# Last tile's expert sum: even DVE/ACT split for every tile, with two weighed banks summed on the tensor engine and a reworked final merge

A Trainium2 kernel in raw Bass, reviewed for correctness before it was run.

## The reference

~~~python
import numpy as np
import jax
import jax.numpy as jnp
def _softmax(x, axis=-1):
    return jax.nn.softmax(x, axis=axis)
def _gelu(x):
    return jax.nn.gelu(x, approximate=True)
def _silu(x):
    return jax.nn.silu(x)
def _sigmoid(x):
    return jax.nn.sigmoid(x)
def _layernorm(x, axis=-1, eps=1e-05):
    m = jnp.mean(x, axis=axis, keepdims=True)
    v = jnp.var(x, axis=axis, keepdims=True)
    return (x - m) / jnp.sqrt(v + eps)
def _scatter_add(tgt, idx, src, axis=0):
    return tgt.at[idx].add(src)
def _segment_sum(src, seg, n):
    return jax.ops.segment_sum(src, seg, n)
kernel_name = 'mk_xattn_ffn_d1_seqx_r8_95a137'
def setup_inputs(seed: int=0):
    np.random.seed(seed)
    _w = jnp.asarray
    def _rec_inputs():
        import jax
        import jax.numpy as jnp
        _rk = jax.random.key(seed)
        x = -0.0002928 + 1 * jax.random.normal(jax.random.fold_in(_rk, 1), (4, 256, 128), jnp.float32)
        _lenS = 256 - jax.random.randint(jax.random.fold_in(_rk, 7), (4,), 0, max(1, 256 // 4) + 1, jnp.int32)
        _lenS2 = 64 - jax.random.randint(jax.random.fold_in(_rk, 8), (4,), 0, max(1, 64 // 4) + 1, jnp.int32)
        _ctx_1024P = jax.random.normal(jax.random.fold_in(_rk, 11), (4, 16, 128), jnp.float32)
        _ctx_1024c = jax.random.dirichlet(jax.random.fold_in(_rk, 511), 0.3 * jnp.ones((16,), jnp.float32), (4, 64))
        _ctx_1024t = jnp.einsum('bsk,bkd->bsd', _ctx_1024c, _ctx_1024P)
        _ctx_1024t = _ctx_1024t * jax.lax.rsqrt(jnp.mean(jnp.square(_ctx_1024t)) + 1e-12) * 0.953939
        ctx_1024 = -1.39393e-06 + 0.999914 * (_ctx_1024t + 0.3 * jax.random.normal(jax.random.fold_in(_rk, 611), (4, 64, 128), jnp.float32))
        return (x, ctx_1024)
    x, ctx_1024 = _rec_inputs()
    def _L0_xattn_setup():
        import jax, jax.numpy as jnp
        import numpy as np
        HEADS = 16
        DIM_HEAD = 64
        QUERY_DIM = 128
        INNER = HEADS * DIM_HEAD
        SCALE = DIM_HEAD ** (-0.5)
        key = jax.random.key(seed)
        ks = jax.random.split(key, 6)
        B, N, M = (2, 256, 256)
        x = jax.random.normal(ks[0], (B, N, QUERY_DIM), dtype=jnp.float32)
        context = jax.random.normal(ks[1], (B, M, QUERY_DIM), dtype=jnp.float32)
        s = QUERY_DIM ** (-0.5)
        Wq = jax.random.normal(ks[2], (QUERY_DIM, INNER), dtype=jnp.float32) * s
        Wk = jax.random.normal(ks[3], (QUERY_DIM, INNER), dtype=jnp.float32) * s
        Wv = jax.random.normal(ks[4], (QUERY_DIM, INNER), dtype=jnp.float32) * s
        Wo = jax.random.normal(ks[5], (INNER, QUERY_DIM), dtype=jnp.float32) * INNER ** (-0.5)
        return {'x': x, 'context': context, 'Wq': Wq, 'Wk': Wk, 'Wv': Wv, 'Wo': Wo}
    _L0_xattn_all = _L0_xattn_setup()
    _L0_xattn_in = {k: v for k, v in _L0_xattn_all.items() if k in ('Wq', 'Wk', 'Wv', 'Wo')}
    del _L0_xattn_all
    def _L0_ffn_setup():
        import jax, jax.numpy as jnp
        import numpy as np
        TOP_K = 2
        key = jax.random.key(seed)
        k1, k2, k3 = jax.random.split(key, 3)
        B, S, H, E, D = (4, 128, 128, 32, 128)
        x = jax.random.normal(k1, (B, S, H), dtype=jnp.float32)
        router_w = jax.random.normal(k2, (E, H), dtype=jnp.float32) * (1.0 / np.sqrt(H))
        bound = float(np.sqrt(6.0 / ((1.0 + 0.01 ** 2) * H)))
        expert_weights = jax.random.uniform(k3, (E, H, D), dtype=jnp.float32, minval=-bound, maxval=bound)
        return {'x': x, 'router_w': router_w, 'expert_weights': expert_weights}
    _L0_ffn_all = _L0_ffn_setup()
    _L0_ffn_in = {k: v for k, v in _L0_ffn_all.items() if k in ('router_w', 'expert_weights')}
    del _L0_ffn_all
    return {'x': x, 'ctx_1024': ctx_1024, 'L0_xattn_Wq': _L0_xattn_in['Wq'], 'L0_xattn_Wk': _L0_xattn_in['Wk'], 'L0_xattn_Wv': _L0_xattn_in['Wv'], 'L0_xattn_Wo': _L0_xattn_in['Wo'], 'L0_ffn_router_w': _L0_ffn_in['router_w'], 'L0_ffn_expert_weights': _L0_ffn_in['expert_weights']}
def reference(x, ctx_1024, L0_xattn_Wq, L0_xattn_Wk, L0_xattn_Wv, L0_xattn_Wo, L0_ffn_router_w, L0_ffn_expert_weights):
    import jax
    import jax.numpy as jnp
    def _L0_xattn_ref(x, context, Wq, Wk, Wv, Wo):
        import jax, jax.numpy as jnp
        import numpy as np
        HEADS = 16
        DIM_HEAD = 64
        QUERY_DIM = 128
        INNER = HEADS * DIM_HEAD
        SCALE = DIM_HEAD ** (-0.5)
        B, N, _ = x.shape
        M = context.shape[1]
        q = (x @ Wq).reshape(B, N, HEADS, DIM_HEAD)
        k = (context @ Wk).reshape(B, M, HEADS, DIM_HEAD)
        v = (context @ Wv).reshape(B, M, HEADS, DIM_HEAD)
        sim = jnp.einsum('bihd,bjhd->bhij', q, k) * SCALE
        attn = jax.nn.softmax(sim, axis=-1)
        out = jnp.einsum('bhij,bjhd->bihd', attn, v)
        out = out.reshape(B, N, INNER)
        return out @ Wo
    def _L0_ffn_ref(x, router_w, expert_weights):
        import jax, jax.numpy as jnp
        import numpy as np
        TOP_K = 2
        B, S, H = x.shape
        E = router_w.shape[0]
        T = B * S
        logits = jnp.einsum('bsh,eh->bse', x, router_w)
        rw = jax.nn.softmax(logits, axis=-1).reshape(T, E)
        x_flat = x.reshape(T, H)
        vals, idx = jax.lax.top_k(rw, TOP_K)
        w_masked = jnp.zeros_like(rw).at[jnp.arange(T)[:, None], idx].set(vals)
        def body(acc, we):
            w_e, W_e = we
            return (acc + x_flat * w_e[:, None] @ W_e, None)
        out_flat, _ = jax.lax.scan(body, jnp.zeros((T, H), dtype=x.dtype), (w_masked.T, expert_weights))
        return out_flat.reshape(B, S, H)
    x = x + _L0_xattn_ref(_layernorm(x, axis=-1), ctx_1024, L0_xattn_Wq, L0_xattn_Wk, L0_xattn_Wv, L0_xattn_Wo)
    x = x + _L0_ffn_ref(_layernorm(x, axis=-1), L0_ffn_router_w, L0_ffn_expert_weights)
    return x
_drawn_inputs = setup_inputs
def setup_inputs(seed=0):
    import zlib
    import numpy as np
    out = dict(_drawn_inputs(seed))
    spreads = {}
    factors = {}
    for name, (base, spread) in spreads.items():
        noise = np.random.default_rng([zlib.crc32(name.encode()), seed]).standard_normal(out[name].shape)
        drawn = base * np.exp(spread * noise) if base else spread * noise
        out[name] = jnp.asarray(drawn.astype(out[name].dtype))
    for name, factor in factors.items():
        out[name] = (out[name] * factor).astype(out[name].dtype)
    return out
~~~

## The kernel before

This version passed the check below.

Parts that the change does not touch are left out, as marked.

~~~python
from contextlib import ExitStack
import numpy as np
import concourse.bass as bass
from concourse import mybir
F32 = mybir.dt.float32
F32R = mybir.dt.float32r
U32 = mybir.dt.uint32
ALU = mybir.AluOpType
ACT = mybir.ActivationFunctionType
AX = mybir.AxisListType
P = 128
B, N, D = 4, 256, 128
M = 64
H, DH = 16, 64
E = 32
NT = B * N // P
TB = N // P
C = H * DH // P
BANK = 512
EB = BANK // D
EC = E // EB
EPS = 1e-5
WARM_UP = 8
SCALE = DH ** -0.5
DVE_CHUNKS = (1, 3, 5, 7)
ND, NA = len(DVE_CHUNKS), EC - len(DVE_CHUNKS)
DVE_MERGED = 3
LAST_DVE_CHUNKS = (1, 3, 5, 6, 7)
FB = 4
LAG = 3
FILLS = [(what, b, half) for what, b in (("K", 0), ("G", 0), ("V", 0), ("U", 0),
                                         ("K", 2), ("G", 1), ("V", 2), ("U", 1),
                                         ("G", 2), ("U", 2), ("G", 3), ("U", 3)) for half in range(2)]
assert len(FILLS) == LAG * EC and len(FILLS) % FB == 0
def dve_fills(n):
    return sum(what != "U" for what, _, _ in FILLS[:n])
def filled(what, b):
    return FILLS.index((what, b, 1)) + 1
def build(nc, x, xT, ctxT, wk, wqT, wv, wo, rwT, we, ident_d, sel_d, iota_d, out):
    with ExitStack() as ctx:
        def sb(name, shape, dt=F32):
            return ctx.enter_context(nc.sbuf_tensor(name, shape, dt))
        def sem(name):
            return ctx.enter_context(nc.semaphore(name))
        x_in = sb("x_in", [P, NT, D])
        ctx_t = sb("ctx_t", [P, B, M])
        wk_sb = sb("wk_sb", [P, H * DH])
        wq_sb = sb("wq_sb", [P, C, P])
        wv_sb = sb("wv_sb", [P, H * DH])
        wo_sb = sb("wo_sb", [P, C, D])
        rw_sb = sb("rw_sb", [P, E])
        we_sb = sb("we_sb", [P, E * D])
        we_hi = sb("we_hi", [P, E * D], F32R)
        we_lo = sb("we_lo", [P, E * D], F32R)
        ident = sb("ident", [P, P])
        sel_in = sb("sel_in", [2 * H, H * M])
        sel = sb("sel", [2 * H, H * M], F32R)
        iota = sb("iota", [P, E])
        warm = sb("warm", [P, 1])
        zeros = sb("zeros", [P, P])
        kt_bd = sb("kt_bd", [P, C, B, 2 * M])
# ... lines 62 to 99 left out
        wt = sb("wt", [P, 2, E])
        acc = sb("acc", [P, 2, 2, D])
        abuf = [w[:, n * BANK:(n + 1) * BANK] for w in (wk_sb, wv_sb) for n in range(2)]
        pacc = sb("pacc", [P, 2, BANK])
        pfold = sb("pfold", [P, 2 * D])
        psum2 = sb("psum2", [P, 2, D])
        o_sb = x_in
        xin_t = x1
        sim = ctx.enter_context(nc.psum_tensor("sim", [P, 2 * BANK], F32))
        attn_ps, misc_ps, *slot_ps = [
            ctx.enter_context(nc.psum_tensor(n, [P, BANK], F32))
            for n in ("attn_ps", "misc_ps", *(f"slot{n}_ps" for n in range(FB)))]
        maxT_ps = misc_ps[0:2 * H, 0:P]
        xnT_ps = misc_ps[:, P:2 * P]
        av_ps = misc_ps[:, 2 * P:3 * P]
        logits_ps = misc_ps[:, 3 * P:3 * P + E]
        ld = {n: sem(f"ld_{n}") for n in ("ctx", "wk0", "wk1", "wq0", "wq1", "x0", "x1", "xT0", "xT1", "ident", "sel",
                                          "iota", "wv", "wo", "rw", "we0", "we1", "we2", "we3")}
        out_stored = sem("out_stored")
# ... lines 119 to 139 left out
        nmaxT_copied = sem("nmaxT_copied")
        shifted = sem("shifted")
        exp_done = sem("exp_done")
        sum_done = sem("sum_done")
        rsum_ready = sem("rsum_ready")
        norm_done = sem("norm_done")
        attnT_ready = sem("attnT_ready")
        attnT_copied = sem("attnT_copied")
        av_ready = sem("av_ready")
        x1_done = sem("x1_done")
        stats2 = sem("stats2")
        ve2_ready = sem("ve2_ready")
        rstd2_ready = sem("rstd2_ready")
        xn_ready = sem("xn_ready")
        xnT_ready = sem("xnT_ready")
        xt_ready = sem("xt_ready")
        xt_hi_ready = sem("xt_hi_ready")
        xt_split = sem("xt_split")
        logits_ready = sem("logits_ready")
        logits_copied = sem("logits_copied")
        top_done = sem("top_done")
        ntop_ready = sem("ntop_ready")
        idx_done = sem("idx_done")
        m1_done = sem("m1_done")
        m12_done = sem("m12_done")
        el_ready = sem("el_ready")
        er_done = sem("er_done")
        w_ready = sem("w_ready")
        ffn_ready = sem("ffn_ready")
        acc_step = sem("acc_step")
        act_weighed = sem("act_weighed")
        pool_added = sem("pool_added")
        folded = sem("folded")
        acc_merged = sem("acc_merged")
        o_ready = sem("o_ready")
        block = ctx.enter_context(nc.Block())
        def of_dve(j, c):
            return c in (DVE_CHUNKS if j < NT - 1 else LAST_DVE_CHUNKS)
        def in_dve(k):
            return sum(of_dve(n // EC, n % EC) for n in range(k))
        def in_act(k):
            return k - in_dve(k)
        def centre_wq(engine, wait_ge, n):
            w = slice(n * C // 2, (n + 1) * C // 2)
            wait_ge(wq_mean_done, n + 1)
            engine.tensor_tensor(wq_sb[:, w, :], wq_sb[:, w, :],
                                 wq_mean[:, w].unsqueeze(2).broadcast_to([P, C // 2, D]),
                                 ALU.subtract).then_inc(wq_ready[n], 1)
        def steps():
            for i in range(NT + LAG):
                yield (i, *(0 <= i - d < NT for d in (0, 1, 2, LAG)))
        @block.sync
        def _(sp):
            sp.dma_start(ctx_t[:, :, :], ctxT).then_inc(ld["ctx"], 16)
            for n in range(2):
                w = slice(n * C // 2, (n + 1) * C // 2)
                sp.dma_start(wq_sb[:, w, :], wqT[:, w, :]).then_inc(ld[f"wq{n}"], 16)
                if n == 0:
                    w = slice(H * DH // 2, H * DH)
                    sp.dma_start(wk_sb[:, w], wk[:, w]).then_inc(ld["wk1"], 16)
            sp.dma_start(xin_t[:, 0:4, :], xT[:, 0:4, :]).then_inc(ld["xT0"], 16)
            sp.dma_start(x_in[:, 0:4, :], x[:, 0:4, :]).then_inc(ld["x0"], 16)
            sp.dma_start(wv_sb[:, :], wv).then_inc(ld["wv"], 16)
            sp.dma_start(wo_sb[:, :, :], wo).then_inc(ld["wo"], 16)
            sp.dma_start(ident[:, :], ident_d).then_inc(ld["ident"], 16)
            sp.dma_start(sel_in[:, :], sel_d).then_inc(ld["sel"], 16)
            sp.dma_start(xin_t[:, 4:8, :], xT[:, 4:8, :]).then_inc(ld["xT1"], 16)
            sp.dma_start(x_in[:, 4:8, :], x[:, 4:8, :]).then_inc(ld["x1"], 16)
            sp.dma_start(iota[:, :], iota_d).then_inc(ld["iota"], 16)
            sp.dma_start(rw_sb[:, :], rwT).then_inc(ld["rw"], 16)
            for n in range(4):
                w = slice(n * E * D // 4, (n + 1) * E * D // 4)
                sp.dma_start(we_sb[:, w], we[:, w]).then_inc(ld[f"we{n}"], 16)
            for j in range(NT):
                sp.wait_ge(o_ready, j + 1)
                sp.dma_start(out[:, j, :], o_sb[:, j, :]).then_inc(out_stored, 16)
            sp.wait_ge(out_stored, 16 * NT)
        @block.tensor
        def _(pe):
            def fill(n):
                what, b, half = FILLS[n]
                ps = slot_ps[n % FB]
                if n >= FB:
                    pe.wait_ge(fill_act, n - FB + 1)
                    pe.wait_ge(fill_dve, dve_fills(n - FB + 1))
                if what == "K" and b == 0:
                    if half == 0:
                        pe.wait_ge(ld["ctx"], 16)
                    pe.wait_ge(ld[f"wk{half}"], 16)
                if what == "G":
                    n = FILLS.index(("K", b // 2 * 2, half)) + 1
                    pe.wait_ge(fill_act, n)
                    pe.wait_ge(fill_dve, dve_fills(n))
                if what == "G" and b == 0:
                    pe.wait_ge(wq_ready[half], 1)
                if what == "V" and b == 0 and half == 0:
                    pe.wait_ge(ld["wv"], 16)
                if what == "U":
                    n = FILLS.index(("V", b // 2 * 2, half)) + 1
                    pe.wait_ge(fill_act, n)
                    pe.wait_ge(fill_dve, dve_fills(n))
                if what == "U" and b == 0:
                    pe.wait_ge(ld["wo"], 16)
                for q in range(4):
                    c = 4 * half + q
                    if what in "KV":
                        w = wk_sb if what == "K" else wv_sb
                        lhs, rhs = w[:, c * P:(c + 1) * P], ctx_t[:, b:b + 2, :]
                    elif what == "G":
                        lhs, rhs = wq_sb[:, c, :], kt_bd[:, c, b, :]
                    else:
                        lhs, rhs = vt_bd[:, c, b, :], wo_sb[:, c, :]
                    mm = nc.tensor.matmul(ps[:, q * P:(q + 1) * P], lhs, rhs, start=True, stop=True)
                mm.then_inc(fill_ready, 1)
            def scores(i):
                b = i // TB
# ... lines 256 to 261 left out
                for s in range(2):
                    w = slice(s * BANK, (s + 1) * BANK)
                    nc.tensor.matmul(sim[:, w], xin_hi[:, i, :], g_hi[:, b, w], start=True, stop=False)
                    nc.tensor.matmul(sim[:, w], xin_hi[:, i, :], g_lo[:, b, w], start=False, stop=False)
                    mm = nc.tensor.matmul(sim[:, w], xin_lo[:, i, :], g_hi[:, b, w], start=False, stop=True)
                mm.then_inc(sim_ready, 1)
            def turn_max(i):
                pe.wait_ge(nmax_ready, i + 1)
                if i == 0:
                    pe.wait_ge(ld["ident"], 16)
                if i >= 2:
                    pe.wait_ge(logits_copied, i - 1)
                nc.tensor.transpose(maxT_ps, nmax_hl[:, i % 2, :].bitcast(F32), ident[:, :]).then_inc(nmaxT_ready, 1)
            def subtract_max(i):
                pe.wait_ge(nmaxT_copied, i + 1)
                if i == 0:
                    pe.wait_ge(sel_ready, 1)
                for s in range(2):
                    w = slice(s * BANK, (s + 1) * BANK)
                    mm = nc.tensor.matmul(sim[:, w], nmaxT[:, i % 2, :], sel[:, w], start=False, stop=True,
                                          skip_group_check=True)
                mm.then_inc(shifted, 1)
            def turn_attn(i, half):
                if half == 0:
# ... lines 286 to 288 left out
                for q in range(4):
                    c = 4 * half + q
                    mm = nc.tensor.transpose(attn_ps[:, q * P:(q + 1) * P],
                                             prob[:, i % 2, 2 * c:2 * c + 2, :], ident[:, :])
                mm.then_inc(attnT_ready, 1)
            def attend(i):
                pe.wait_ge(attnT_copied, 2 * i + 2)
                if i:
                    pe.wait_ge(x1_done, i)
                if i % TB == 0:
                    pe.wait_ge(fill_act, filled("U", i // TB))
                for c in range(C):
                    mm = nc.tensor.matmul(av_ps, at[:, i % 2, c, :], u_sb[:, i // TB, c, :],
                                          start=(c == 0), stop=(c == C - 1))
                mm.then_inc(av_ready, 1)
            def turn_xn(i):
                pe.wait_ge(xn_ready, i + 1)
                if i + 1 < NT:
                    pe.wait_ge(nmaxT_copied, i + 2)
                if i:
                    pe.wait_ge(logits_copied, i)
                nc.tensor.transpose(xnT_ps, xn[:, i % 2, :], ident[:, :]).then_inc(xnT_ready, 1)
            def router(i):
                pe.wait_ge(xt_hi_ready, i + 1)
                if i == 0:
                    pe.wait_ge(ld["rw"], 16)
                nc.tensor.matmul(logits_ps, xt[:, i % 2, :], rw_sb[:, :], start=True, stop=True).then_inc(logits_ready, 1)
            def slot(i, c):
                if i < LAG:
                    return fill(EC * i + c)
                j = i - LAG
                if j >= NT:
                    return
                k = EC * j + c
                if c == 0:
                    pe.wait_ge(xt_split, j + 1)
                if k < EC and k % 2 == 0:
                    pe.wait_ge(we_lo_ready, k // 2 + 1)
                if k < FB:
                    n = len(FILLS) - FB + k + 1
                    pe.wait_ge(fill_act, n)
                    pe.wait_ge(fill_dve, dve_fills(n))
                elif of_dve((k - FB) // EC, (k - FB) % EC):
                    pe.wait_ge(acc_step, EB * in_dve(k - FB + 1))
                else:
                    pe.wait_ge(act_weighed, in_act(k - FB + 1))
                o = slot_ps[k % FB][:, :]
                w = slice(c * BANK, (c + 1) * BANK)
                nc.tensor.matmul(o, xt_hi[:, j % 2, :], we_hi[:, w], start=True, stop=False)
                nc.tensor.matmul(o, xt_hi[:, j % 2, :], we_lo[:, w], start=False, stop=False)
                nc.tensor.matmul(o, xt_lo[:, j % 2, :], we_hi[:, w], start=False,
                                 stop=True).then_inc(ffn_ready, 1)
            for i, tile0, tile1, tile2, experts in steps():
                if i == 0:
                    pe.wait_ge(zeros_ready, 1)
                    for _ in range(WARM_UP):
                        nc.tensor.matmul(slot_ps[0][:, 0:P], zeros[:, :], zeros[:, :], start=True, stop=True)
                    slot(0, 0)
                    slot(0, 1)
                    slot(0, 2)
                    slot(0, 3)
                    slot(0, 4)
                    slot(0, 5)
                    scores(0)
                    slot(0, 6)
                    slot(0, 7)
                    turn_max(0)
                    continue
                if i == 1:
                    slot(1, 0)
                    subtract_max(0)
                    slot(1, 1)
                    slot(1, 2)
                    scores(1)
                    slot(1, 3)
                    slot(1, 4)
                    turn_attn(0, 0)
                    turn_max(1)
                    slot(1, 5)
                    turn_attn(0, 1)
                    subtract_max(1)
                    slot(1, 6)
                    attend(0)
                    slot(1, 7)
                    continue
                if i == 2:
# ... lines 375 to 382 left out
                    slot(2, 4)
                    turn_attn(1, 1)
                    turn_max(2)
                    slot(2, 5)
                    subtract_max(2)
                    attend(1)
                    slot(2, 6)
                    slot(2, 7)
                    continue
                slot(i, 0)
                if tile0:
                    scores(i)
                if tile2:
                    turn_xn(i - 2)
                slot(i, 1)
                if tile1:
                    turn_attn(i - 1, 0)
                if tile2:
                    router(i - 2)
                slot(i, 2)
                if tile1:
                    turn_attn(i - 1, 1)
                if tile0:
                    turn_max(i)
                slot(i, 3)
                slot(i, 4)
                if tile0:
                    subtract_max(i)
                if tile1:
                    attend(i - 1)
                slot(i, 5)
                slot(i, 6)
                slot(i, 7)
        @block.vector
        def _(dve):
            def mean_wq(n):
                w = slice(n * C // 2, (n + 1) * C // 2)
                dve.wait_ge(ld[f"wq{n}"], 16)
                nc.vector.tensor_reduce(wq_sum[:, w], wq_sb[:, w, :], AX.X, ALU.add).then_inc(wq_summed, 1)
                dve.wait_ge(wq_summed, n + 1)
                nc.vector.tensor_scalar(wq_mean[:, w], wq_sum[:, w], 1.0 / D, None, ALU.mult).then_inc(wq_mean_done, 1)
            def variance_1(q):
                dve.wait_ge(ld[f"x{q}"], 16)
                for t in range(4 * q, 4 * q + 4):
                    nc.vector.bn_stats(st1[:, t, :], x_in[:, t, :]).then_inc(stats1, 1)
                for t in range(4 * q, 4 * q + 4):
                    dve.wait_ge(stats1, 4 * q + t + 1)
                    nc.vector.bn_aggr(mv1[:, t, :], st1[:, t, :]).then_inc(stats1, 1)
                dve.wait_ge(stats1, 8 * q + 8)
                nc.vector.tensor_scalar(ve1[:, 4 * q:4 * q + 4], mv1[:, 4 * q:4 * q + 4, 1], EPS, SCALE ** -2,
                                        ALU.add, ALU.mult).then_inc(ve1_ready, 1)
            def rest_x(q):
                dve.wait_ge(xin_hi_ready, q + 1)
                t = slice(4 * q, 4 * q + 4)
                nc.vector.tensor_tensor(xin_lo[:, t, :], xin_t[:, t, :], xin_hi[:, t, :].bitcast(F32),
                                        ALU.subtract).then_inc(xin_lo_ready, 1)
            def max_of(i):
                dve.wait_ge(sim_ready, i + 1)
                nc.vector.tensor_reduce(nmax[:, i % 2, :], sim[:, :].rearrange("p (h k) -> p h k", h=H),
                                        AX.X, ALU.max, negate=True).then_inc(nmax_done, 1)
            def max_hi(i):
                dve.wait_ge(nmax_done, i + 1)
                if i >= 2:
                    dve.wait_ge(nmaxT_ready, i - 1)
                nc.vector.tensor_copy(nmax_hl[:, i % 2, 0:H], nmax[:, i % 2, :]).then_inc(nmax_hi_done, 1)
            def max_lo(i):
                dve.wait_ge(nmax_hi_done, i + 1)
                nc.vector.tensor_tensor(nmax_hl[:, i % 2, H:2 * H], nmax[:, i % 2, :],
                                        nmax_hl[:, i % 2, 0:H].bitcast(F32), ALU.subtract).then_inc(nmax_ready, 1)
            def sum_of(i):
                dve.wait_ge(exp_done, i + 1)
                nc.vector.tensor_reduce(psum_h[:, i % 2, :], prob[:, i % 2, :, :], AX.X, ALU.add).then_inc(sum_done, 1)
            def sum_inverse(i):
                dve.wait_ge(sum_done, i + 1)
# ... lines 457 to 459 left out
            def residual(i):
                dve.wait_ge(av_ready, i + 1)
                nc.vector.tensor_tensor(x1[:, i, :], av_ps, x_in[:, i, :], ALU.add).then_inc(x1_done, 1)
            def stats_2(i):
                dve.wait_ge(x1_done, i + 1)
# ... lines 465 to 468 left out
            def variance_2(i):
                dve.wait_ge(stats2, 2 * i + 2)
                nc.vector.tensor_scalar(ve2[:, i:i + 1], mv2[:, i, 1:2], EPS, None, ALU.add).then_inc(ve2_ready, 1)
            def apply_norm_2(i):
                dve.wait_ge(rstd2_ready, i + 1)
# ... lines 474 to 477 left out
            def rest_xt(i):
                dve.wait_ge(xt_hi_ready, i + 1)
                if i >= 2:
                    dve.wait_ge(ffn_ready, EC * (i - 1))
                nc.vector.tensor_tensor(xt_lo[:, i % 2, :], xt[:, i % 2, :], xt_hi[:, i % 2, :].bitcast(F32),
                                        ALU.subtract).then_inc(xt_split, 1)
            def top_values(i):
                dve.wait_ge(logits_copied, i + 1)
                nc.vector.max(top8[:, i % 2, :], lg[:, i % 2, :]).then_inc(top_done, 1)
            def minus_top(i):
                dve.wait_ge(top_done, i + 1)
                nc.vector.tensor_scalar(ntop[:, i % 2, :], top8[:, i % 2, 0:1], -1.0, None, ALU.mult).then_inc(ntop_ready, 1)
            def top_places(i):
                nc.vector.max_index(idx8[:, i % 2, :], top8[:, i % 2, :], lg[:, i % 2, :]).then_inc(idx_done, 1)
            def mask_first(i):
                dve.wait_ge(idx_done, i + 1)
                nc.vector.tensor_scalar(m1[:, i % 2, :], iota[:, :], idx8[:, i % 2, 0:1], None,
                                        ALU.is_equal).then_inc(m1_done, 1)
            def mask_both(i):
                dve.wait_ge(m1_done, i + 1)
                nc.vector.scalar_tensor_tensor(m12[:, i % 2, :], iota[:, :], idx8[:, i % 2, 1:2], m1[:, i % 2, :],
                                               ALU.is_equal, ALU.add).then_inc(m12_done, 1)
            def weight_scale(i):
                dve.wait_ge(el_ready, i + 1)
                nc.vector.reciprocal(er[:, i % 2, :], es[:, i % 2, :]).then_inc(er_done, 1)
            def weights(i):
                p = i % 2
                dve.wait_ge(er_done, i + 1)
                dve.wait_ge(m12_done, i + 1)
                if i >= 2:
                    dve.wait_ge(act_weighed, NA * (i - 1))
                nc.vector.scalar_tensor_tensor(wt[:, p, :], el[:, p, :], er[:, p, 0:1], m12[:, p, :],
                                               ALU.mult, ALU.mult).then_inc(w_ready, 1)
            def slot(i, c, *quarters):
                if i < LAG:
                    if 0 in quarters:
                        fill(EC * i + c)
                    return
                j = i - LAG
                if j >= NT or not of_dve(j, c):
                    return
                k = EC * j + c
                for q in quarters:
                    n = EB * in_dve(k) + q
                    first = n - EB * in_dve(EC * j)
                    if q == 0:
                        dve.wait_ge(ffn_ready, k + 1)
                    if first == 0:
                        dve.wait_ge(w_ready, j + 1)
                        if j >= 2:
                            dve.wait_ge(acc_merged, j - 1)
                    if first >= 2:
                        dve.wait_ge(acc_step, n - 1)
                    y = slot_ps[k % FB][:, q * D:(q + 1) * D]
                    w = wt[:, j % 2, EB * c + q:EB * c + q + 1]
                    if first == 1:
                        ins = nc.vector.tensor_scalar(acc[:, j % 2, 1, :], y, w, None, ALU.mult)
                    else:
                        chain = acc[:, j % 2, n % 2, :]
                        before = x1[:, j, :] if first == 0 else chain
                        ins = nc.vector.scalar_tensor_tensor(chain, y, w, before, ALU.mult, ALU.add)
                    ins.then_inc(acc_step, 1)
            def merge(j):
                steps_done = EB * in_dve(EC * (j + 1))
                dve.wait_ge(folded, 2 * j + 2)
                dve.wait_ge(acc_step, steps_done - 1)
                nc.vector.tensor_tensor(psum2[:, 1, :], psum2[:, 0, :], acc[:, j % 2, 0, :],
                                        ALU.add).then_inc(acc_merged, 1)
                dve.wait_ge(acc_merged, j + 1)
                dve.wait_ge(acc_step, steps_done)
                nc.vector.tensor_tensor(o_sb[:, j, :], psum2[:, 1, :], acc[:, j % 2, 1, :],
                                        ALU.add).then_inc(o_ready, 1)
            def fill(n):
                what, b, half = FILLS[n]
                ps = slot_ps[n % FB]
                c = slice(4 * half, 4 * half + 4)
                if what in "KV":
                    dst = kt_bd if what == "K" else vt_bd
                    dve.wait_ge(fill_ready, n + 1)
                    nc.vector.tensor_copy(dst[M:P, c, b:b + 2, M:2 * M],
                                          ps[M:P, :].rearrange("p (c b k) -> p c b k", c=4, b=2)
                                          ).then_inc(fill_dve, 1)
                if what == "G":
                    w = slice(half * BANK, (half + 1) * BANK)
                    dve.wait_ge(fill_act, n + 1)
                    nc.vector.tensor_tensor(g_lo[:, b, w], ps[:, :], g_hi[:, b, w].bitcast(F32),
                                            ALU.subtract).then_inc(fill_dve, 1)
            def round_experts(n):
                dve.wait_ge(ld[f"we{n}"], 16)
                w = slice(n * E * D // 4, (n + 1) * E * D // 4)
                nc.vector.tensor_copy(we_hi[:, w], we_sb[:, w]).then_inc(we_hi_ready, 1)
            for i, tile0, tile1, tile2, experts in steps():
                if i == 0:
                    nc.vector.memset(zeros[:, :], 0.0).then_inc(zeros_ready, 1)
                    nc.vector.memset(vt_bd[M:P, :, :, 0:M], 0.0)
                    mean_wq(0)
                    centre_wq(nc.vector, dve.wait_ge, 0)
                    mean_wq(1)
                    slot(0, 0, 0)
                    slot(0, 1, 0)
                    variance_1(0)
                    rest_x(0)
                    slot(0, 2, 0)
                    slot(0, 3, 0)
                    slot(0, 4, 0)
# ... lines 583 to 693 left out
        def _(act):
# ... lines 695 to 710 left out
                nc.scalar.activation(prob[:, i % 2, :, :], sim[:, :].rearrange("p (h k) -> p h k", h=H),
                                     ACT.Exp, scale=rstd1[:, i:i + 1]).then_inc(exp_done, 1)
            def copy_attnT(i, half):
                act.wait_ge(attnT_ready, 2 * i + half + 1)
                if i >= 2:
                    act.wait_ge(av_ready, i - 1)
                nc.scalar.activation(at[:, i % 2, 4 * half:4 * half + 4, :],
                                     attn_ps[:, :].rearrange("p (c n) -> p c n", c=4),
                                     ACT.Copy).then_inc(attnT_copied, 1)
            def copy_xnT(i):
                act.wait_ge(xnT_ready, i + 1)
                if i >= 2:
                    act.wait_ge(xt_split, i - 1)
                    act.wait_ge(logits_ready, i - 1)
                    act.wait_ge(ffn_ready, EC * (i - 1))
                nc.scalar.activation(xt[:, i % 2, :], xnT_ps, ACT.Copy).then_inc(xt_ready, 1)
                nc.scalar.activation(xt_hi[:, i % 2, :], xnT_ps, ACT.Copy).then_inc(xt_hi_ready, 1)
            def copy_logits(i):
                act.wait_ge(logits_ready, i + 1)
                if i >= 2:
                    act.wait_ge(idx_done, i - 1)
                nc.scalar.activation(lg[:, i % 2, :], logits_ps, ACT.Copy).then_inc(logits_copied, 1)
            def router_exp(i):
                act.wait_ge(ntop_ready, i + 1)
                act.wait_ge(logits_copied, i + 1)
                if i >= 2:
                    act.wait_ge(w_ready, i - 1)
                nc.scalar.activation(el[:, i % 2, :], lg[:, i % 2, :], ACT.Exp, bias=ntop[:, i % 2, 0:1],
                                     accum_out=es[:, i % 2, 0:1]).then_inc(el_ready, 1)
            def slot(i, c):
                if i < LAG:
                    return fill(EC * i + c)
                j = i - LAG
                if j >= NT or of_dve(j, c):
                    return
                k = EC * j + c
                n = in_act(k)
                act.wait_ge(ffn_ready, k + 1)
                act.wait_ge(w_ready, j + 1)
                if n >= len(abuf):
                    before = n - len(abuf)
                    act.wait_ge(pool_added, (NA - 1) * (before // NA) + max(before % NA, 1))
                for q in range(EB):
                    e = EB * c + q
                    ins = nc.scalar.activation(abuf[n % len(abuf)][:, q * D:(q + 1) * D],
                                               slot_ps[k % FB][:, q * D:(q + 1) * D], ACT.Copy,
                                               scale=wt[:, j % 2, e:e + 1])
                ins.then_inc(act_weighed, 1)
            def fill(n):
                what, b, half = FILLS[n]
                ps = slot_ps[n % FB]
                c = slice(4 * half, 4 * half + 4)
                w = slice(half * BANK, (half + 1) * BANK)
                if n == 0:
                    act.wait_ge(zeroed, 3)
                if what == "V" and n == FILLS.index(("V", 0, 0)):
                    act.wait_ge(zeroed, 4)
                act.wait_ge(fill_ready, n + 1)
                if what in "KV":
                    dst = kt_bd if what == "K" else vt_bd
                    ins = nc.scalar.activation(dst[0:M, c, b:b + 2, 0:M],
                                               ps[0:M, :].rearrange("p (c b k) -> p c b k", c=4, b=2), ACT.Copy)
                elif what == "G":
                    ins = nc.scalar.activation(g_hi[:, b, w], ps[:, :], ACT.Copy)
                else:
                    ins = nc.scalar.activation(u_sb[:, b, c, :], ps[:, :].rearrange("p (c d) -> p c d", c=4), ACT.Copy)
                ins.then_inc(fill_act, 1)
# ... lines 778 to 844 left out
                    router_exp(i - 2)
                slot(i, 4)
                slot(i, 5)
                slot(i, 6)
                slot(i, 7)
        @block.gpsimd
        def _(pool):
            nc.gpsimd.memset(mhalf[:, :], -0.5).then_inc(zeroed, 1)
            pool.wait_ge(zeroed, 1)
            nc.gpsimd.memset(kt_bd[0:M, :, :, M:2 * M], 0.0).then_inc(zeroed, 1)
            pool.wait_ge(zeroed, 2)
            nc.gpsimd.memset(kt_bd[M:P, :, :, 0:M], 0.0).then_inc(zeroed, 1)
            pool.wait_ge(zeroed, 3)
            def rstd_1(q):
                pool.wait_ge(ve1_ready, q + 1)
                nc.gpsimd.tensor_tensor(rstd1[:, 4 * q:4 * q + 4], ve1[:, 4 * q:4 * q + 4], mhalf[:, 0:4],
                                        ALU.pow).then_inc(rstd1_ready, 1)
            def rest_experts(n):
                pool.wait_ge(we_hi_ready, n + 1)
                w = slice(n * E * D // 4, (n + 1) * E * D // 4)
                nc.gpsimd.tensor_tensor(we_lo[:, w], we_sb[:, w], we_hi[:, w].bitcast(F32),
                                        ALU.subtract).then_inc(we_lo_ready, 1)
            def normalise_probs(i):
                pool.wait_ge(rsum_ready, i + 1)
                nc.gpsimd.tensor_tensor(prob[:, i % 2, :, :], prob[:, i % 2, :, :],
                                        rsum_h[:, i % 2, :].unsqueeze(2).broadcast_to([P, H, M]),
                                        ALU.mult).then_inc(norm_done, 1)
            def rstd_2(i):
                pool.wait_ge(ve2_ready, i + 1)
                nc.gpsimd.tensor_tensor(rstd2[:, i:i + 1], ve2[:, i:i + 1], mhalf[:, 0:1],
                                        ALU.pow).then_inc(rstd2_ready, 1)
            def slot(i, c):
                j = i - LAG
                if not 0 <= j < NT or of_dve(j, c):
                    return
                n = in_act(EC * j + c)
                m = n - NA * j
                if m == 0:
                    return
                pool.wait_ge(act_weighed, n + 1)
                if m == 1:
                    before = abuf[(n - 1) % len(abuf)]
                else:
                    pool.wait_ge(pool_added, (NA - 1) * j + m - 1)
                    before = pacc[:, m % 2, :]
                nc.gpsimd.tensor_tensor(pacc[:, (m + 1) % 2, :], before, abuf[n % len(abuf)],
                                        ALU.add).then_inc(pool_added, 1)
            def fold(j):
                banks = in_act(EC * (j + 1)) - NA * j
                pool.wait_ge(pool_added, (NA - 1) * j + banks - 1)
                a = pacc[:, banks % 2, :]
                nc.gpsimd.tensor_tensor(pfold[:, :], a[:, 0:2 * D], a[:, 2 * D:4 * D], ALU.add).then_inc(folded, 1)
                pool.wait_ge(folded, 2 * j + 1)
                if j > NT - DVE_MERGED:
                    pool.wait_ge(acc_merged, j)
                nc.gpsimd.tensor_tensor(psum2[:, 0, :], pfold[:, 0:D], pfold[:, D:2 * D], ALU.add).then_inc(folded, 1)
            def merge(j):
                pool.wait_ge(acc_step, EB * ND * (j + 1))
                nc.gpsimd.tensor_tensor(psum2[:, 1, :], acc[:, j % 2, 0, :], acc[:, j % 2, 1, :], ALU.add).then_inc(acc_merged, 1)
                pool.wait_ge(acc_merged, j + 1)
                pool.wait_ge(folded, 2 * j + 2)
                nc.gpsimd.tensor_tensor(o_sb[:, j, :], psum2[:, 0, :], psum2[:, 1, :], ALU.add).then_inc(o_ready, 1)
            nc.gpsimd.memset(vt_bd[0:M, :, :, M:2 * M], 0.0).then_inc(zeroed, 1)
            pool.wait_ge(zeroed, 4)
            centre_wq(nc.gpsimd, pool.wait_ge, 1)
            rstd_1(0)
            for i, tile0, tile1, tile2, experts in steps():
                slot(i, 0)
                slot(i, 1)
                slot(i, 2)
                slot(i, 3)
                if tile1:
                    rstd_2(i - 1)
                if tile0:
                    normalise_probs(i)
                if i < LAG:
                    rest_experts(i)
                if i == 1:
                    rstd_1(1)
                slot(i, 4)
                slot(i, 5)
                slot(i, 6)
# ... lines 927 to 933 left out
_OUT = (B, N, D)
def kernel(**inputs):
# ... lines 936 to 938 left out
    laid = {
# ... lines 940 to 947 left out
        "we": a["L0_ffn_expert_weights"].transpose(1, 0, 2).reshape(D, E * D),
        "ident": np.eye(P, dtype=np.float32),
        "sel": np.tile(np.repeat(np.eye(H, dtype=np.float32), M, axis=1), (2, 1)),
        "iota": np.tile(np.arange(E, dtype=np.float32), (P, 1)),
# ... lines 952 to 954 left out
    for name, v in laid.items():
        v = np.ascontiguousarray(v)
        arrays[f"in_{name}"] = v
        args.append(nc.dram_tensor(f"in_{name}", v.shape, mybir.dt.from_np(v.dtype), kind="ExternalInput").ap())
    args.append(nc.dram_tensor("out_0", (P, NT, D), F32, kind="ExternalOutput").ap())
    build(nc, *args)
    r = _run(nc, [arrays], core_ids=[0])
    got = r.results[0]["out_0"]
    return got.transpose(1, 0, 2).reshape(_OUT)
~~~

## The change

Every tile now uses the same split: DVE takes chunks 1, 3, 5, 7 and ACT takes 0, 2, 4, 6, so the last tile no longer gives DVE a fifth chunk. To shorten the tail, Pool adds only the first two ACT banks of the last tile. The tensor engine sums the eight quarters of the other two by identity matmuls accumulated into the idle `attn_ps` bank. DVE then adds that sum to its odd chain in `pfold` and finishes the tile from there.

~~~diff
--- before.py
+++ after.py
@@ -24,9 +24,9 @@
 SCALE = DH ** -0.5
 DVE_CHUNKS = (1, 3, 5, 7)
 ND, NA = len(DVE_CHUNKS), EC - len(DVE_CHUNKS)
 DVE_MERGED = 3
-LAST_DVE_CHUNKS = (1, 3, 5, 6, 7)
+SUMMED_BY_PE = 2
 FB = 4
 LAG = 3
 FILLS = [(what, b, half) for what, b in (("K", 0), ("G", 0), ("V", 0), ("U", 0),
                                          ("K", 2), ("G", 1), ("V", 2), ("U", 1),
@@ -169,15 +169,17 @@
         acc_step = sem("acc_step")
         act_weighed = sem("act_weighed")
         pool_added = sem("pool_added")
         folded = sem("folded")
+        banks_summed = sem("banks_summed")
+        half_merged = sem("half_merged")
         acc_merged = sem("acc_merged")
         o_ready = sem("o_ready")
         block = ctx.enter_context(nc.Block())
-        def of_dve(j, c):
-            return c in (DVE_CHUNKS if j < NT - 1 else LAST_DVE_CHUNKS)
         def in_dve(k):
-            return sum(of_dve(n // EC, n % EC) for n in range(k))
+            return k // EC * ND + sum(c < k % EC for c in DVE_CHUNKS)
+        def banks_of_pool(j):
+            return NA - SUMMED_BY_PE * (j == NT - 1)
         def in_act(k):
             return k - in_dve(k)
         def centre_wq(engine, wait_ge, n):
             w = slice(n * C // 2, (n + 1) * C // 2)
@@ -327,9 +329,9 @@
                 if k < FB:
                     n = len(FILLS) - FB + k + 1
                     pe.wait_ge(fill_act, n)
                     pe.wait_ge(fill_dve, dve_fills(n))
-                elif of_dve((k - FB) // EC, (k - FB) % EC):
+                elif (k - FB) % EC in DVE_CHUNKS:
                     pe.wait_ge(acc_step, EB * in_dve(k - FB + 1))
                 else:
                     pe.wait_ge(act_weighed, in_act(k - FB + 1))
                 o = slot_ps[k % FB][:, :]
@@ -337,8 +339,16 @@
                 nc.tensor.matmul(o, xt_hi[:, j % 2, :], we_hi[:, w], start=True, stop=False)
                 nc.tensor.matmul(o, xt_hi[:, j % 2, :], we_lo[:, w], start=False, stop=False)
                 nc.tensor.matmul(o, xt_lo[:, j % 2, :], we_hi[:, w], start=False,
                                  stop=True).then_inc(ffn_ready, 1)
+            def sum_banks():
+                for n in range(NA * NT - SUMMED_BY_PE, NA * NT):
+                    pe.wait_ge(act_weighed, n + 1)
+                    for q in range(EB):
+                        mm = nc.tensor.matmul(attn_ps[:, 0:D], ident[:, :], abuf[n % len(abuf)][:, q * D:(q + 1) * D],
+                                              start=(n == NA * NT - SUMMED_BY_PE and q == 0),
+                                              stop=(n == NA * NT - 1 and q == EB - 1))
+                mm.then_inc(banks_summed, 1)
             for i, tile0, tile1, tile2, experts in steps():
                 if i == 0:
                     pe.wait_ge(zeros_ready, 1)
                     for _ in range(WARM_UP):
@@ -412,8 +422,9 @@
                     attend(i - 1)
                 slot(i, 5)
                 slot(i, 6)
                 slot(i, 7)
+            sum_banks()
         @block.vector
         def _(dve):
             def mean_wq(n):
                 w = slice(n * C // 2, (n + 1) * C // 2)
@@ -513,9 +524,9 @@
                     if 0 in quarters:
                         fill(EC * i + c)
                     return
                 j = i - LAG
-                if j >= NT or not of_dve(j, c):
+                if j >= NT or c not in DVE_CHUNKS:
                     return
                 k = EC * j + c
                 for q in quarters:
                     n = EB * in_dve(k) + q
@@ -537,17 +548,21 @@
                         before = x1[:, j, :] if first == 0 else chain
                         ins = nc.vector.scalar_tensor_tensor(chain, y, w, before, ALU.mult, ALU.add)
                     ins.then_inc(acc_step, 1)
             def merge(j):
-                steps_done = EB * in_dve(EC * (j + 1))
                 dve.wait_ge(folded, 2 * j + 2)
-                dve.wait_ge(acc_step, steps_done - 1)
+                dve.wait_ge(acc_step, EB * ND * (j + 1) - 1)
                 nc.vector.tensor_tensor(psum2[:, 1, :], psum2[:, 0, :], acc[:, j % 2, 0, :],
                                         ALU.add).then_inc(acc_merged, 1)
+                dve.wait_ge(acc_step, EB * ND * (j + 1))
+                rest = acc[:, j % 2, 1, :]
+                if j == NT - 1:
+                    dve.wait_ge(banks_summed, 1)
+                    nc.vector.tensor_tensor(pfold[:, 0:D], attn_ps[:, 0:D], rest, ALU.add).then_inc(half_merged, 1)
+                    dve.wait_ge(half_merged, 1)
+                    rest = pfold[:, 0:D]
                 dve.wait_ge(acc_merged, j + 1)
-                dve.wait_ge(acc_step, steps_done)
-                nc.vector.tensor_tensor(o_sb[:, j, :], psum2[:, 1, :], acc[:, j % 2, 1, :],
-                                        ALU.add).then_inc(o_ready, 1)
+                nc.vector.tensor_tensor(o_sb[:, j, :], psum2[:, 1, :], rest, ALU.add).then_inc(o_ready, 1)
             def fill(n):
                 what, b, half = FILLS[n]
                 ps = slot_ps[n % FB]
                 c = slice(4 * half, 4 * half + 4)
@@ -740,9 +755,9 @@
             def slot(i, c):
                 if i < LAG:
                     return fill(EC * i + c)
                 j = i - LAG
-                if j >= NT or of_dve(j, c):
+                if j >= NT or c in DVE_CHUNKS:
                     return
                 k = EC * j + c
                 n = in_act(k)
                 act.wait_ge(ffn_ready, k + 1)
@@ -874,12 +889,14 @@
                 nc.gpsimd.tensor_tensor(rstd2[:, i:i + 1], ve2[:, i:i + 1], mhalf[:, 0:1],
                                         ALU.pow).then_inc(rstd2_ready, 1)
             def slot(i, c):
                 j = i - LAG
-                if not 0 <= j < NT or of_dve(j, c):
+                if not 0 <= j < NT or c in DVE_CHUNKS:
                     return
                 n = in_act(EC * j + c)
-                m = n - NA * j
+                m = n % NA
+                if m >= banks_of_pool(j):
+                    return
                 if m == 0:
                     return
                 pool.wait_ge(act_weighed, n + 1)
                 if m == 1:
@@ -889,9 +906,9 @@
                     before = pacc[:, m % 2, :]
                 nc.gpsimd.tensor_tensor(pacc[:, (m + 1) % 2, :], before, abuf[n % len(abuf)],
                                         ALU.add).then_inc(pool_added, 1)
             def fold(j):
-                banks = in_act(EC * (j + 1)) - NA * j
+                banks = banks_of_pool(j)
                 pool.wait_ge(pool_added, (NA - 1) * j + banks - 1)
                 a = pacc[:, banks % 2, :]
                 nc.gpsimd.tensor_tensor(pfold[:, :], a[:, 0:2 * D], a[:, 2 * D:4 * D], ALU.add).then_inc(folded, 1)
                 pool.wait_ge(folded, 2 * j + 1)
~~~

## The check

The check is the build for the chip, then a run in the instruction-level simulator with its race detector on. The run must end, and the outputs must be finite and agree with the reference within bounds. The ways it can end:

A. it passes
B. a data race: two accesses to the same memory (SBUF, PSUM or DRAM) that nothing orders, a PSUM bank conflict among them
C. a semaphore race: a wait that different increments can meet, or an increment or clear that is not ordered with a wait and can change what the wait sees
D. deadlock or hang: instructions wait on each other for ever, whether the build finds the cycle, the simulator stops, or the run times out
E. NaN or inf turns up in an output or on the way
F. wrong values: finite, but they differ from the reference by more than the check allows
G. a read of memory that was never written or still holds another tile's data, or an access out of bounds
H. the build refuses the kernel: no space, an operand or instruction that the hardware rules do not allow, or a check of the builder such as low-precision accumulation
I. the chip stops the program with an error

## The review, before the run

Constants: NT=8, EC=8, EB=4, NA=ND=4, FB=4, LAG=3. The last tile j=7 owns ACT banks n=28..31, and `banks_of_pool(7)` is 2.

**attn_ps reuse (PE writes, ACT read it earlier, DVE reads it now).** The last earlier reader is ACT's `copy_attnT(7, 1)`. In step 8, PE ran `attend(7)`, which waits `attnT_copied >= 2 * 7 + 2 = 16`. `sum_banks()` comes after step 10 in PE order, so the write follows that read. DVE reads only after `dve.wait_ge(banks_summed, 1)`, incremented by the last of eight matmuls. No other engine touches this bank then, so there is no bank conflict.

**Accumulation group.** `start` is true only for n=30, q=0, and `stop` only for n=31, q=3. All eight matmuls write the same 128 columns with nothing between them in that bank. The start flag clears the bits left by the transposes. With `ident` stationary the product is the abuf slice itself. Both operands are F32, and PE already waited for `ld["ident"]` in `turn_max(0)`.

**abuf.** PE reads abuf[2] and abuf[3] after `act_weighed` reaches 31 and 32; ACT makes exactly 32 increments. ACT overwrites them under `pool_added`:
- n=30: before=26, so the wait is 3*6+2=20, the m=2 add of tile 6.
- n=31: before=27, so the wait is 21, the m=3 add of tile 6.

Tiles 0..6 supply 21 increments and tile 7 one more, so both waits are met without the skipped adds. Nothing overwrites abuf[2] or abuf[3] after PE reads them.

**Pool.** `m = n % NA` gives 0..3. In tile 7, m=2 and m=3 return. m=1 writes `pacc[:, 0, :]` and brings `pool_added` to 22. `fold(7)` waits for 21+2-1=22 and reads `pacc[:, 2 % 2, :]`, the same half.

**pfold.** Pool's second fold op reads it and raises `folded` to 16. DVE's `merge(7)` begins with `dve.wait_ge(folded, 16)`, so its write to `pfold[:, 0:D]` follows Pool's write and read. The final read follows `half_merged >= 1`.

**DVE counts.** Tile 7 runs steps 112..127. `acc_step >= 127` covers step 126, the last on even chain 0. `acc_step >= 128` covers odd chain 1 before `rest` is read. For j=5 and 6 the final add still has both the `acc_merged` and `acc_step` waits, only in the other order. `acc_merged` reaches 8: Pool gives five and DVE three.

**Slot reuse on PE.** k=62 frees chunk 58, needing `act_weighed >= in_act(59) = 30`, which is bank n=29. k=63 frees chunk 59, needing `acc_step >= 4 * in_dve(60) = 120`. Both match the producers. The closed form of `in_dve` equals the old sum for tiles 0 to 6.

**Deadlock.** `sum_banks` waits only on ACT. ACT's chunk 6 waits on `ffn_ready` 63, `w_ready`, and tile 6's Pool adds. PE has issued all expert matmuls before `sum_banks`. DVE waits for PE only in `merge(7)`, which already needed every DVE step. No cycle appears.

**Coverage and numerics.** Pool supplies chunks 0 and 2, PE 4 and 6, DVE 1, 3, 5, 7 plus `x1`. Each term appears once; only the order of addition changes. Routing and top-2 choice are untouched.

**Operands.** The new DVE add has one PSUM and one SBUF input, like `residual`. The matmul output is 128 fp32 columns, inside one bank.

**Least trust.** The omitted DVE loop deserves the least. It must keep all quarters of 1, 3, 5, 7 before `merge(7)` and must not name `of_dve` or `LAST_DVE_CHUNKS`. The old `merge(7)` also waited on every DVE step, so the order was already required. Calls for chunk 6 now simply return. ACT's visible loop has an unconditional `slot(i, 6)`.

Chances: A 93%, B 2%, C 1%, D 1%, E 0.5%, F 1%, G 0.5%, H 1%, I 0%.

Forecast: A.

## The result

The version passed the check.

## Why

**The outcome.** The build, the race detector and the value check all passed. The lines below explain why; no version with one of them removed was run.

**`attn_ps` used a second time.** PE wrote attention transposes there and ACT read them. In step 8, PE's `attend(7)` runs `pe.wait_ge(attnT_copied, 2 * i + 2)`, which is 16 and ACT's last copy out. `sum_banks()` stands after the whole loop in PE order, so its first write follows that copy. DVE reads only after `dve.wait_ge(banks_summed, 1)`, and the eighth matmul carries that increment.

**The accumulation group.** `start` holds only for n=30, q=0, and `stop` only for n=31, q=3. The opening matmul clears the bank's written bits and overwrites; the other seven add to the same 128 columns. On a chip, had the `q == 0` term been dropped, each quarter of bank 30 would have restarted the sum and three would have been lost: wrong values.

**Placement of `sum_banks()`.** It waits for `act_weighed` 31 and 32. ACT reaches those only after `ffn_ready` 61 (k=60) and 63 (k=62). All these expert matmuls stand earlier in PE's order. With the call placed ahead of `slot(i, 6)`, PE would have waited on an ACT step that needs a later PE matmul, and nothing could move.

**Pool's shortened chain.** `banks_of_pool(7)` is 2, so m=2 and m=3 return. Tiles 0 to 6 raise `pool_added` by 21, and m=1 of tile 7 makes 22. `fold(7)` waits for 3*7+2-1=22 and reads `pacc[:, 0, :]`, the half that m=1 wrote. A fold left at four banks would wait for 24 and hang. Without the early return, m=3 would write the same half of `pacc` that `fold(7)` reads, and the wait for 22 would not cover that write.

**`abuf`.** ACT's waits for n=30 and n=31 come to 20 and 21, which tile 6's adds supply; the skipped adds are not needed. No later bank overwrites `abuf[2]` or `abuf[3]`, so PE's reads need no release.

**`pfold` shared by Pool and DVE.** Pool's last read of it raises `folded` to 16. `merge(7)` opens with `dve.wait_ge(folded, 2 * j + 2)`, also 16, before DVE writes `pfold[:, 0:D]`. A wait for 15 would have let that write race with Pool's second add. The final add reads `pfold` behind `dve.wait_ge(half_merged, 1)`; the Trainium skill's VectorE page says that program order alone does not make such a read safe.

**Coverage.** Pool adds chunks 0 and 2, PE 4 and 6, DVE the odd chunks and `x1`. Each term enters once.

**Not settled.** The pass gives no error margin and no time, so whether the tail became shorter is not known. The calls in the omitted DVE and Pool loops are judged only through the pass.

## On a chip

Nothing shown ran on a chip, so the speed of the new tail and the exactness of the fp32 identity sum there are open. The Trainium skill's PSUM page says that two engines in one bank and quadrant at once raise an error with wrong data; in the code, `attnT_copied` and `banks_summed` keep ACT, PE and DVE apart in `attn_ps`.

## The review in hindsight

The review forecast the pass correctly. The deciding step was to put numbers on the two places where Pool now does less than its neighbours might expect: `pool_added` ends at 22, `fold(7)` waits for exactly 22, and ACT's waits of 20 and 21 need no add of tile 7. It also tied the reuse of `attn_ps` to `attend(7)` and the write to `pfold` to `folded` at 16.

One sentence is wrong as written: "DVE waits for PE only in `merge(7)`". DVE also waits on PE through `fill_ready`, `ffn_ready`, `sim_ready`, `nmaxT_ready`, `av_ready` and `xnT_ready`. The conclusion survives because PE makes all those increments before it reaches `sum_banks()`, so none can depend on the new waits.

The `abuf` paragraph works out n=30 and n=31 only. For n=28 and n=29 the wait is 19 in both cases, the m=1 add of tile 6, and that holds too.

## What to carry to other kernels

When one engine's share of a chain is cut for a single trip, recount every wait that derives from the old share: the fold's count, the buffer half it picks, and the release of each source buffer. When an idle PSUM bank gets a second use, find the wait that proves its last reader finished, and check that only the first matmul of the new group has the start flag. When a new PE step waits on another engine, check that everything needed from PE to reach that wait, directly or through other engines, stands earlier in PE's order.
